# A change to a kernel

A Trainium2 kernel in raw Bass. Each change is traced through the code before it is run; then its result is given, and at the end why.

## The inputs

From the reference program:

~~~python
kernel_name = 'mk_macaron_d1_jaxref_r8_92c561'
_drawn_inputs = setup_inputs
def setup_inputs(seed: int=0):
    np.random.seed(seed)
    _w = jnp.asarray
    def _L0_attn_setup():
        import jax, jax.numpy as jnp
        import numpy as np
        B, L, D_INNER, N_STATE, DT_RANK = (2, 128, 256, 16, 64)
        key = jax.random.key(seed)
        k0, k1, k2, k3 = jax.random.split(key, 4)
        x = jax.random.normal(k0, (B, L, D_INNER), dtype=jnp.float32)
        W_x = jax.random.normal(k1, (DT_RANK + 2 * N_STATE, D_INNER), dtype=jnp.float32) * 0.02
        W_dt = jax.random.uniform(k2, (D_INNER, DT_RANK), minval=-0.1, maxval=0.1, dtype=jnp.float32)
        inv_dt_min = float(np.log(np.expm1(0.001)))
        inv_dt_max = float(np.log(np.expm1(0.1)))
        b_dt = jax.random.uniform(k3, (D_INNER,), minval=inv_dt_min, maxval=inv_dt_max, dtype=jnp.float32)
        A_log = jnp.log(jnp.broadcast_to(jnp.arange(1, N_STATE + 1, dtype=jnp.float32), (D_INNER, N_STATE)))
        D = jnp.ones((D_INNER,), dtype=jnp.float32)
        return {'x': x, 'W_x': W_x, 'W_dt': W_dt, 'b_dt': b_dt, 'A_log': A_log, 'D': D}
    _L0_attn_in = _L0_attn_setup()
    def _L0_ffn_setup():
        import jax, jax.numpy as jnp
        import numpy as np
        SEQ, BS, D, F, E = (128, 2, 256, 256, 8)
        key = jax.random.key(seed)
        ks = jax.random.split(key, 8)
        s = 0.02
        return {'hidden_states': jax.random.normal(ks[0], (SEQ, BS, D), jnp.float32), 'router_w': jax.random.normal(ks[1], (D, E), jnp.float32) * s, 'gate_w': jax.random.normal(ks[2], (E, D, F), jnp.float32) * s, 'up_w': jax.random.normal(ks[3], (E, D, F), jnp.float32) * s, 'down_w': jax.random.normal(ks[4], (E, F, D), jnp.float32) * s, 'shared_gate_w': jax.random.normal(ks[5], (D, F), jnp.float32) * s, 'shared_up_w': jax.random.normal(ks[6], (D, F), jnp.float32) * s, 'shared_down_w': jax.random.normal(ks[7], (F, D), jnp.float32) * s}
    _L0_ffn_in = _L0_ffn_setup()
    _d = {'L0_attn_x': _L0_attn_in['x'], 'L0_attn_W_x': _L0_attn_in['W_x'], 'L0_attn_W_dt': _L0_attn_in['W_dt'], 'L0_attn_b_dt': _L0_attn_in['b_dt'], 'L0_attn_A_log': _L0_attn_in['A_log'], 'L0_attn_D': _L0_attn_in['D'], 'L0_ffn_router_w': _L0_ffn_in['router_w'], 'L0_ffn_gate_w': _L0_ffn_in['gate_w'], 'L0_ffn_up_w': _L0_ffn_in['up_w'], 'L0_ffn_down_w': _L0_ffn_in['down_w'], 'L0_ffn_shared_gate_w': _L0_ffn_in['shared_gate_w'], 'L0_ffn_shared_up_w': _L0_ffn_in['shared_up_w'], 'L0_ffn_shared_down_w': _L0_ffn_in['shared_down_w']}
    _x0 = _d['L0_attn_x']
    _d['L0_attn_x'] = jax.random.normal(jax.random.fold_in(jax.random.key(seed), 1), (4, 512, 256), dtype=_x0.dtype)
    del _x0
    return _d
def setup_inputs(seed=0):
    import zlib
    import numpy as np
    out = dict(_drawn_inputs(seed))
    spreads = {'L0_attn_D': (1.0, 0.2)}
    factors = {'L0_attn_W_x': 4.722,
     'L0_attn_W_dt': 8.0,
     'L0_attn_b_dt': 7.197,
     'L0_attn_A_log': 6.79,
     'L0_ffn_router_w': 8.0,
     'L0_ffn_gate_w': 8.0,
     'L0_ffn_up_w': 8.0,
     'L0_ffn_down_w': 8.0,
     'L0_ffn_shared_gate_w': 4.54,
     'L0_ffn_shared_up_w': 4.483,
     'L0_ffn_shared_down_w': 4.482}
    for name, (base, spread) in spreads.items():
        noise = np.random.default_rng([zlib.crc32(name.encode()), seed]).standard_normal(out[name].shape)
        drawn = base * np.exp(spread * noise) if base else spread * noise
        out[name] = jnp.asarray(drawn.astype(out[name].dtype))
    for name, factor in factors.items():
        out[name] = (out[name] * factor).astype(out[name].dtype)
    return out
~~~

## The kernel

This version passes the check below. Parts that the changes do not touch are left out, as marked.

~~~python
from contextlib import ExitStack
import concourse.bass as bass
from concourse import mybir
ALU = mybir.AluOpType
ACT = mybir.ActivationFunctionType
AX = mybir.AxisListType
F32 = mybir.dt.float32
BF16 = mybir.dt.bfloat16
I32 = mybir.dt.int32
U32 = mybir.dt.uint32
P = 128
LN_EPS = 1e-5
def macaron_kernel(nc, x, w_xT, w_dtT, b_dt, a_log, d_skip, router_w, gate_w, up_w, down_w,
                   sh_gate_w, sh_up_w, sh_down_w, out):
    BATCH, L, D = x.shape
    E, _, F = gate_w.shape
    R = w_dtT.shape[0]
    N = a_log.shape[1]
    KC = D // P
    LT = L // P
    GT = BATCH * LT
    TOK = GT * P
    RUNS = 2
    NR = GT + E - 1
    WIDE = (D + 2, 2 * D + 2)
    XR = 7
    AHEAD = 3
    RING = 4
    TURNS = 3
    STATES = BATCH * N
    BY_DVE = (((2, 2, 2, 1, 1, 2, 2, 2, 0, 0, 0, 1, 0, 1, 0, 1),) + ((1, 1, 2, 1, 1, 2, 2, 2, 0, 0, 0, 1, 0, 1, 0, 1),) * 2
              + ((1, 1, 2, 1, 1, 1, 1, 0, 1, 1, 1, 0, 1, 1, 1, 1),))
# ... lines 33 to 38 stand in the diff
    row_tiles = [t.rearrange("(t p) w -> p t w", p=P) for t in rows]
    rest = nc.dram_tensor("rest", [TOK, D], F32, kind="Internal").ap()
    rest_tiles = rest.rearrange("(t p) d -> p t d", p=P)
    token_out = nc.dram_tensor("token_out", [TOK, D], F32, kind="Internal").ap()
    c_dram = nc.dram_tensor("c_dram", [BATCH, N, L], F32, kind="Internal").ap()
    out_flat = out.rearrange("b l d -> (b l) d")
    token_out_tiles = token_out.rearrange("(t p) d -> p t d", p=P)
    with ExitStack() as ctx:
        def sb(name, shape, dt=F32):
            return ctx.enter_context(nc.sbuf_tensor(name, shape, dt))
        def sem(name):
            return ctx.enter_context(nc.semaphore(name))
        x_sb = sb("x_sb", [P, GT, D])
        xn_no = sb("xn_no", [P, GT, D + 2])
        xnT = sb("xnT", [P, KC, TOK])
# ... lines 54 to 62 stand in the diff
        a_neg = sb("a_neg", [P, KC, N])
        dt_sb = sb("dt_sb", [P, KC, 2 * L])
        dtx_t = sb("dtx_t", [P, 2, LT, D])
        ident = sb("ident", [P, P])
        before = sb("before", [P, P], BF16)
# ... lines 68 to 100 left out
        w_exp = sb("w_exp", [P, KC, L])
        tt = sb("tt", [P, 2, 4, P])
        th = sb("th", [P, 2, F])
        q_sb = sb("q_sb", [P, 2, F])
        h_sb = sb("h_sb", [P, 2, F])
        y_sb = sb("y_sb", [P, 4, D])
        da = sb("da", [P, RING, KC, L])
        hs = sb("hs", [P, RING, KC, L])
        dbx_t = sb("dbx_t", [P, TURNS, LT, D])
        gs = sb("gs", [P, 2, KC, L])
        c_sb = sb("c_sb", [P, RING, L])
        xn = xn_no[:, :, 0:D]
        sh_th = hs[:, 0]
        sh_q = hs[:, 1]
        sh_h = gs
        xr = da[:].rearrange("p u k t -> p (u k t)")[:, 0:XR * WIDE[1]].rearrange("p (u w) -> p u w", u=XR)
        of_place = dbx_t[:, 0].rearrange("p i d -> p (i d)").bitcast(BF16).rearrange("p (i q) -> p i q", i=GT)
# ... lines 118 to 124 stand in the diff
        last = dbx_t[:, 1].rearrange("p i d -> p (i d)").rearrange("p (k t) -> p k t", k=KC)
        pair = [ctx.enter_context(nc.psum_tensor(f"bank{2 * i}", [P, 2, 512], F32)) for i in range(4)]
        bank = [pair[i // 2][:, i % 2, :] for i in range(8)]
        H = bank[0:2]
        T, Y = bank[2], bank[3]
        YA = bank[6:8]
        YS = bank[4:6]
        DBX = (pair[0], pair[2])
        YR = (Y, YS[0])
        SEQ = [b[:, 0:2 * NR].rearrange("p (c j) -> p c j", c=2) for b in (YA[0], T)]
        B_T = Y[:, 0:BATCH * LT * N].rearrange("p (b i n) -> p b i n", b=BATCH, i=LT)
# ... lines 136 to 138 left out
        x_in = [sem(f"x_in{b}") for b in range(BATCH)]
        small_in = sem("small_in")
        a_log_in = sem("a_log_in")
        router_in = sem("router_in")
        shared_in = sem("shared_in")
        experts_in = sem("experts_in")
        consts = sem("consts")
        pool_chain = sem("pool_chain")
        dve_chain = sem("dve_chain")
        ln_stats, ln_rstd, ln_xn, ln_tp, ln_xnT = (sem(f"ln_{s}") for s in ("stats", "rstd", "xn", "tp", "xnT"))
        rt_logits, rt_top, rt_exp, rt_onehot, rt_count, rt_read, rt_expert, rt_score, rt_place, rt_seq, rt_ids = (
            sem(f"rt_{s}") for s in ("logits", "top", "exp", "onehot", "count", "read", "expert", "score", "place", "seq",
                                     "ids"))
        sh_gu, sh_tanh, sh_mul, sh_hidden, sh_y, sh_x = (
            sem(f"sh_{s}") for s in ("gu", "tanh", "mul", "hidden", "y", "x"))
        ff_gu, ff_tanh, ff_mul, ff_hidden, ff_tp, ff_tpc, ff_y, ff_yc = (
            sem(f"ff_{s}") for s in ("gu", "tanh", "mul", "hidden", "tp", "tpc", "y", "yc"))
        ff_in = [sem(f"ff_in{u}") for u in range(XR)]
        rest_in = [sem(f"rest_in{u}") for u in range(XR)]
        ff_out = [sem(f"ff_out{u}") for u in range(4)]
        xn_out = sem("xn_out")
        rest_out = sem("rest_out")
        rows_full = sem("rows_full")
        xr_set = sem("xr_set")
        da_zero = sem("da_zero")
# ... lines 164 to 172 stand in the diff
            sem(f"sc_{s}") for s in ("da", "act", "dve", "dbx", "h", "g", "tp", "x"))
        sc_last = sem("sc_last")
        def pj_bank(b, k):
            return YA[k] if b == 0 else T
        def turn_bank(c, q):
# ... lines 178 to 184 left out
        def states_by(engine, s):
            return sum(engine in (("dve",) if v else ()) + (("act",) if v < LT else ()) for v in sum(BY_DVE, ())[0:s])
        def last_one(s):
            return s == STATES - 1
        def seq(b):
            return slice((b % 2) * L, (b % 2 + 1) * L)
# ... lines 191 to 196 left out
        def _(sp):
            def rows_of(b):
                return slice(b * LT, (b + 1) * LT)
            for b in range(BATCH):
                sp.dma_start(x_sb[:, rows_of(b), :], x_rows[:, rows_of(b), :]).then_inc(x_in[b], 16)
                if b == 0:
                    sp.dma_start(w_rt[:], router_w.rearrange("(k p) e -> p k e", p=P)).then_inc(router_in, 16)
            sp.dma_start(w_gu[:, :, SHARED, 0:F], sh_gate_w.rearrange("(k p) f -> p k f", p=P)).then_inc(shared_in, 16)
            sp.dma_start(w_gu[:, :, SHARED, F:], sh_up_w.rearrange("(k p) f -> p k f", p=P)).then_inc(shared_in, 16)
            sp.dma_start(w_dn[:, :, SHARED, :], sh_down_w.rearrange("(k p) f -> p k f", p=P)).then_inc(shared_in, 16)
            for k in range(KC):
                for w, lo in ((gate_w, 0), (up_w, F)):
                    sp.dma_start(w_gu[:, k, 0:E, lo:lo + F],
# ... lines 210 to 218 stand in the diff
                sp.wait_ge(rt_score, r + 1)
                for b in range(BATCH):
                    sp.dma_start(row_tiles[0][:, rows_of(b), :], xn_no[:, rows_of(b), :]).then_inc(xn_out, 16)
                for b in range(BATCH if r == 1 else 0):
                    sp.dma_start(row_tiles[1][:, rows_of(b), 0:D + 2], xn_no[:, rows_of(b), :]).then_inc(rows_full, 16)
            def rest_rows(b):
                sp.wait_ge(sh_x, GT // 2 + LT // 2 * (b + 1))
                sp.dma_start(rest_tiles[:, rows_of(b), :], x_sb[:, rows_of(b), :]).then_inc(rest_out, 16)
# ... lines 227 to 233 stand in the diff
                if s >= RING:
                    sp.wait_ge(sc_g, s - RING + 1)
                sp.dma_start(c_sb[:, s % RING, :], c_dram[s // N, s % N:s % N + 1, :].to_broadcast([P, L])).then_inc(c_in[s % RING], 16)
            xn_rows(0)
            for u in range(4):
                sp.wait_ge(ff_out[u], 16 * uses(u))
            for b in range(BATCH):
                sp.dma_start(xn[:, rows_of(b), :], token_out_tiles[:, rows_of(b), :]).then_inc(back_in[b], 16)
# ... lines 242 to 249 left out
            for u in range(4):
                sp.wait_ge(ff_out[u], 16 * uses(u) * RUNS)
        @block.gpsimd
        def _(pool):
            chain = [0]
            def link(ins):
                chain[0] += 1
                ins.then_inc(pool_chain, 1)
                pool.wait_ge(pool_chain, chain[0])
            nc.gpsimd.memset(ident[:], 0.0)
# ... lines 260 to 267 left out
            nc.gpsimd.iota(tile_one[:], [[1, GT]], base=1, channel_multiplier=0, allow_small_or_imprecise_dtypes=True)
            nc.gpsimd.iota(col_no[:], [[1, P]], base=0, channel_multiplier=0, allow_small_or_imprecise_dtypes=True)
            link(nc.gpsimd.iota(part_no[:], [[0, 1]], base=0, channel_multiplier=1, allow_small_or_imprecise_dtypes=True))
            nc.gpsimd.affine_select(out=ident[:], in_=ident[:], compare_op=ALU.not_equal, fill=1.0, base=0,
                                    pattern=[[-1, P]], channel_multiplier=1)
# ... lines 273 to 278 stand in the diff
                link(nc.gpsimd.tensor_scalar(var_eps[:, tiles], mv[:, tiles, 1], 1.0, LN_EPS, ALU.mult, ALU.add))
                nc.gpsimd.tensor_tensor(rstd[:, tiles], var_eps[:, tiles], neg_half[:], ALU.pow).then_inc(ln_rstd, 1)
            def normalise(c, b):
                pool.wait_ge(ln_rstd, BATCH * c + b + 1)
                for i in range(LT * b, LT * (b + 1)):
                    nc.gpsimd.tensor_scalar(xn[:, i], x_sb[:, i, :], mv[:, i, 0:1], rstd[:, i:i + 1],
                                            ALU.subtract, ALU.mult).then_inc(ln_xn, 1)
            def experts(r):
                rows_back = (token_out, out_flat)[r]
                def gather(j, lo, hi, source, done):
                    u = j % XR
                    nc.gpsimd.indirect_dma_start(
                        out=xr[:, u, lo:hi], out_offset=None, in_=source,
# ... lines 292 to 301 left out
                if r == 1:
                    pool.wait_ge(rest_out, 16 * BATCH)
                    for j in range(XR):
                        gather(j, WIDE[0], WIDE[1], rest, rest_in)
# ... lines 306 to 317 left out
            def combine(b):
                pool.wait_ge(sh_x, LT // 2 * (b + 1))
                pool.wait_ge(back_in[b], 16)
                tiles = slice(LT * b, LT * (b + 1))
                nc.gpsimd.tensor_tensor(x_sb[:, tiles], xn[:, tiles], x_sb[:, tiles], ALU.add).then_inc(back_x, 1)
            def scan(b):
                for n in range(N):
# ... lines 325 to 331 left out
                    nc.gpsimd.tensor_tensor(gs[:, s % 2], hs[:, s % RING], c_sb[:, s % RING].unsqueeze(1).to_broadcast([P, KC, L]),
# ... lines 333 to 339 left out
                        rstd_of(2, b - 1)
                        if b < BATCH - 1:
                            normalise(2, b - 1)
            for b in range(BATCH):
                rstd_of(0, b)
# ... lines 345 to 351 stand in the diff
            for b in range(BATCH - 1):
                rstd_of(1, b)
            normalise(1, BATCH - 2)
            for b in range(BATCH):
                scan(b)
# ... lines 357 to 359 left out
        def _(act):
            def ln_copy(c, q):
                act.wait_ge(ln_tp, (GT // 2) * c + q + 1)
                src = turn_bank(c, q).rearrange("p (i k t) -> p i k t", i=2, k=KC)
                dst = xnT[:, :, 2 * q * P:(2 * q + 2) * P].rearrange("p k (i t) -> p i k t", i=2)
                nc.scalar.activation(dst, src, ACT.Copy).then_inc(ln_xnT, 1)
# ... lines 366 to 368 left out
            def shared_tanh(r, b, fo):
# ... lines 370 to 373 left out
                nc.scalar.activation(sh_th[:, u % 2], shared_banks(r, b, fo)[0], ACT.Tanh, scale=0.5).then_inc(sh_tanh, 1)
            def routed(r):
                def tanh(j):
# ... lines 377 to 379 left out
                    nc.scalar.activation(th[:, j % 2], H[j % 2][:, 0:F], ACT.Tanh, scale=xr[:, j % XR, D:D + 1]).then_inc(ff_tanh, 1)
                def copy(j, lo=0, hi=4):
                    act.wait_ge(ff_tp, (NR + 2) * r + j + 2)
                    nc.scalar.activation(tt[:, (j + 1) % 2, lo:hi], T[:, lo * P:hi * P].rearrange("p (a t) -> p a t", t=P),
                                         ACT.Copy).then_inc(ff_tpc, 1)
                copy(-1, lo=2)
                for j in range(NR):
                    tanh(j)
                    copy(j, lo=2 if j == 0 else 0, hi=2 if j == NR - 1 else 4)
                copy(NR, hi=2)
            def route(r):
                act.wait_ge(rt_top, r + 1)
                nc.scalar.activation(score[:, 0], top[:], ACT.Exp, scale=-1.0).then_inc(rt_exp, 1)
            def project_copy(b):
                act.wait_ge(pj_all, b + 1)
# ... lines 395 to 415 stand in the diff
                for k in range(KC):
                    nc.scalar.activation(da[:, s % RING, k, 1:L], dt_sb[:, k, seq(s // N)][:, 1:L], ACT.Exp,
                                         scale=a_neg[:, k, s % N:s % N + 1]).then_inc(sc_da, 1)
            def outer(s):
                b, n = divmod(s, N)
# ... lines 421 to 425 left out
                act.wait_ge(pj_btc, b + 1)
                act.wait_ge(pj_dtx, 2 * b + (mine + 1) // 2)
                for i in range(mine):
                    step = nc.scalar.activation(dbx_t[:, s % TURNS, i, :], dtx_t[:, b % 2, i, :], ACT.Copy, scale=b_t[:, b, i, n:n + 1])
                step.then_inc(sc_act, 1)
            def ahead(s):
                if s % N == 0:
                    act.wait_ge(pj_dt, KC * (s // N + 1))
                decay(s)
                outer(s)
            def scan(b):
                more = b + 1 < BATCH
                for n in range(N):
                    if N * b + n + AHEAD < STATES:
                        ahead(N * b + n + AHEAD)
                    if b == 1 and n == 0:
# ... lines 442 to 453 stand in the diff
                    if b == 0 and n == 15:
                        ln_copy(1, 6)
                    turn = 13 if more else 10
                    if b > 0 and n in (turn, turn + 1):
                        ln_copy(2, 2 * (b - 1) + n - turn)
# ... lines 459 to 464 left out
            routed(0)
            act.wait_ge(a_log_in, 16)
            nc.scalar.activation(a_exp[:], a_in[:], ACT.Exp).then_inc(a_ready, 1)
            act.wait_ge(a_ready, 1)
            nc.scalar.activation(a_neg[:], a_exp[:], ACT.Copy, scale=-1.0).then_inc(a_ready, 1)
# ... lines 470 to 479 stand in the diff
            ln_copies(1, 1)
            act.wait_ge(a_ready, 2)
            ahead(0)
            ln_copy(1, 4)
            for s in range(1, AHEAD):
# ... lines 485 to 499 left out
        def _(pe):
            def ln_transposes(c, q):
                pe.wait_ge(ln_xn, GT * c + 2 * q + 2)
                if c == 2:
                    pe.wait_ge(ln_xnT, (GT // 2) * c + q)
                    pe.wait_ge(pj_dtx, 2 * min(q // 2 + 3, BATCH))
                elif c == 1:
                    if q == 0:
                        pe.wait_ge(sh_hidden, 6)
                    if q == 6:
                        pe.wait_ge(pj_copy, 3)
                    if q >= 2:
                        pe.wait_ge(ln_xnT, GT // 2 + q)
                elif q >= 2:
                    pe.wait_ge(ln_xnT, q - 1)
                dst = turn_bank(c, q)
                for i in range(2):
                    for k in range(KC):
                        last = nc.tensor.transpose(dst[:, (i * KC + k) * P:(i * KC + k + 1) * P],
                                                   xn[:, 2 * q + i, k * P:(k + 1) * P], ident[:])
# ... lines 520 to 523 left out
            def route(r, b):
# ... lines 525 to 528 left out
                for i in range(LT * b, LT * (b + 1)):
                    for k in range(KC):
                        last = nc.tensor.matmul(LG[r][:, i, :], xnT[:, k, i * P:(i + 1) * P], w_rt[:, k, :],
# ... lines 532 to 545 left out
            def shared_down(r, b, halves=(0, 1)):
# ... lines 547 to 551 left out
                if (r, b) == (0, 3):
                    pe.wait_ge(pj_dtx, 2)
                elif (r, b) == (1, 0):
                    pe.wait_ge(sc_x, KC * BATCH)
                for q in (2 * b + h for h in halves):
                    if q >= 2 and (r, b) != (0, 3):
                        pe.wait_ge(sh_x, (GT // 2) * r + q - 1)
                    for i in range(2):
                        for k in range(KC):
                            t = (2 * q + i) % LT
                            last = nc.tensor.matmul(shared_out(r, q)[:, i * D:(i + 1) * D], hidden_rows(r, b)[:, k, t * P:(t + 1) * P],
                                                    w_dn[:, k, SHARED, :], start=(k == 0), stop=(k == KC - 1))
                    last.then_inc(sh_y, 1)
            def shared_gate_up(r, b, fo):
                if (r, b, fo) == (0, 3, 1):
                    pe.wait_ge(sh_x, 6)
                elif (r, b) == (1, 0):
                    pe.wait_ge(sc_h, STATES - 1 + fo)
                elif b > 0:
# ... lines 571 to 577 left out
                for w, dst in zip((0, F), shared_banks(r, b, fo)):
                    for k in range(KC):
                        last = nc.tensor.matmul(dst, w_gu[:, k, SHARED, w + fo * P:w + (fo + 1) * P],
                                                xnT[:, k, b * L:(b + 1) * L], start=(k == 0), stop=(k == KC - 1))
                last.then_inc(sh_gu, 1)
            def routed(r):
# ... lines 584 to 592 left out
                def turn(j):
                    if j >= 0:
                        pe.wait_ge(ff_tpc, (NR + 2) * r + j + 1)
                    if j >= 1:
                        pe.wait_ge(ff_hidden, NR * r + j)
                        for k in range(KC):
                            last = nc.tensor.transpose(T[:, k * P:(k + 1) * P], h_sb[:, (j - 1) % 2, k * P:(k + 1) * P], ident[:])
                    if j + 1 < NR:
                        u = (j + 1) % XR
                        pe.wait_ge(ff_in[u], 16 * (xr_uses(u) * r + (j + 1) // XR + 1))
                        for k in range(KC):
                            last = nc.tensor.transpose(T[:, (2 + k) * P:(3 + k) * P], xr[:, u, k * P:(k + 1) * P], ident[:])
                    last.then_inc(ff_tp, 1)
                def down(j):
# ... lines 607 to 610 left out
                    elif j == 1:
                        pe.wait_ge(sh_x, (4, GT)[r])
                    for k in range(KC):
                        last = nc.tensor.matmul(YR[j % 2][:, 0:D], tt[:, j % 2, k], w_dn[:, k, bass.ds(e, 1), :].squeeze(1),
# ... lines 615 to 628 left out
                down(NR - 1)
            def project(b):
                lo = b * L
                pe.wait_ge(ln_xnT, GT // 2 + 2 * b + 2)
                if b > 0:
# ... lines 634 to 640 stand in the diff
                if b == 0:
                    pe.wait_ge(sh_hidden, 6)
# ... lines 643 to 649 stand in the diff
                if b > 0 and k > 0:
# ... lines 651 to 657 stand in the diff
                    pe.wait_ge(pj_dtx, 2 * b + h)
                dst = YA[h] if b == 0 else T
                for i in range(2):
                    for k in range(KC):
                        lo = (b % 2) * L + (2 * h + i) * P
                        mm = nc.tensor.transpose(dst[:, (i * KC + k) * P:(i * KC + k + 1) * P], dt_sb[:, k, lo:lo + P], ident[:])
                mm.then_inc(pj_tp, 1)
            def turn_dbx(s):
                if s >= 2:
                    pe.wait_ge(sc_h, s - 1)
                elif s == 0:
# ... lines 669 to 673 left out
                for k in range(KC):
                    for i in range(LT):
                        mm = nc.tensor.transpose(DBX[s % 2][:, k, i * P:(i + 1) * P], dbx_t[:, s % TURNS, i, k * P:(k + 1) * P], ident[:])
                mm.then_inc(sc_dbx, 1)
            def add(s):
                if s == 0:
                    pe.wait_ge(sh_x, GT // 2)
                elif s % N == 0:
# ... lines 682 to 684 left out
                for k in range(KC):
# ... lines 686 to 688 left out
                    for i in range(LT):
                        mm = nc.tensor.matmul(YA[k][:, i * P:(i + 1) * P], products[:, k, i * P:(i + 1) * P], ident[:],
                                              start=(s % N == 0 and i == 0), stop=(s % N == N - 1), is_transpose=True, skip_group_check=True)
                mm.then_inc(sc_tp, 1)
            def skip(b):
                lo = b * L
                if b == 0:
                    pe.wait_ge(consts, 1 + KC)
                for k in range(KC):
                    for i in range(LT):
                        nc.tensor.matmul(YA[k][:, i * P:(i + 1) * P], xnT[:, k, lo + i * P:lo + (i + 1) * P], d_diag[:, k, :],
                                         start=False, stop=False, skip_group_check=True)
            def scan(b):
                more = b + 1 < BATCH
                for n in range(N):
                    s = N * b + n
                    if more and n == 4:
                        project_bt(b + 1)
                    if not more and n in ROUTES:
# ... lines 708 to 710 left out
                    if s == 0:
                        shared_down(0, 3, (1,))
                        ln_transposes(1, 5)
                        project(1)
                    if last_one(s):
# ... lines 716 to 728 stand in the diff
                    if (b, n) in ((0, 13), (1, N - 1)):
                        project(b + 2)
                    if b == 0 and n in (14, 15):
                        ln_transposes(1, n - 8)
            pe.wait_ge(consts, 1)
            for _ in range(14):
                nc.tensor.matmul(YA[1][:, 0:P], ident[:], ident[:], start=True, stop=True)
# ... lines 736 to 747 left out
            shared_down(0, 0)
            sequence(0)
            shared_gate_up(0, 1, 1)
            shared_down(0, 1)
            routed(0)
# ... lines 753 to 759 stand in the diff
                project_z(0, k)
            project_bt(0)
            for fo in range(KC):
                shared_gate_up(0, 3, fo)
            ln_transposes(1, 2)
            for h in range(2):
                turn_dt(0, h)
# ... lines 767 to 773 left out
            add(STATES - 1)
# ... lines 775 to 793 left out
        def _(dve):
            chain = [0]
            def link(ins):
                chain[0] += 1
                ins.then_inc(dve_chain, 1)
                dve.wait_ge(dve_chain, chain[0])
            def stats_of(c, b):
                for i in range(LT * b, LT * (b + 1)):
                    last = nc.vector.bn_stats(stats[:, i], x_sb[:, i, :])
                link(last)
# ... lines 804 to 806 left out
            def normalise(c, b):
                dve.wait_ge(ln_stats, BATCH * c + b + 1)
                dve.wait_ge(ln_rstd, BATCH * c + b + 1)
                for i in range(LT * b, LT * (b + 1)):
                    nc.vector.tensor_scalar(xn[:, i], x_sb[:, i, :], mv[:, i, 0:1], rstd[:, i:i + 1],
                                            ALU.subtract, ALU.mult).then_inc(ln_xn, 1)
            def shared_hidden(r, b, fo):
# ... lines 814 to 816 left out
                nc.vector.scalar_tensor_tensor(out=sh_q[:, fo], in0=sh_th[:, fo], scalar=1.0, in1=gate,
                                               op0=ALU.add, op1=ALU.mult).then_inc(sh_mul, 1)
                dve.wait_ge(sh_mul, u + 1)
                nc.vector.tensor_tensor(hidden_rows(r, b)[:, fo], sh_q[:, fo], up, ALU.mult).then_inc(sh_hidden, 1)
            def route(r):
# ... lines 822 to 824 left out
                link(nc.vector.tensor_tensor(is_top[:], LG[r], top[:].unsqueeze(2).to_broadcast([P, GT, E]), ALU.is_equal))
                e_row = e_less[:].unsqueeze(1).to_broadcast([P, GT, E])
                link(nc.vector.tensor_tensor(cand[:], is_top[:], e_row, ALU.mult))
                link(nc.vector.tensor_reduce(first[:], cand[:], AX.X, ALU.min))
# ... lines 829 to 835 left out
                link(nc.vector.tensor_scalar(score[:, 1], score[:, 0], 1.0, None, ALU.add))
                link(nc.vector.reciprocal(score[:, 2], score[:, 1]))
                nc.vector.tensor_scalar(xn_no[:, :, D], score[:, 2], 0.5, None, ALU.mult)
                nc.vector.scalar_tensor_tensor(out=xn_no[:, :, D + 1], in0=score[:, 2], scalar=0.25, in1=score[:, 2],
# ... lines 840 to 845 left out
                link(nc.vector.tensor_tensor_scan(upto[:].rearrange(flat), keep[:].rearrange(flat),
                                                  COUNT.rearrange(flat), 0.0, ALU.mult, ALU.add))
                nc.vector.tensor_tensor(slot_m[:, 0], upto[:], COUNT, ALU.subtract)
                link(nc.vector.tensor_tensor(over[:], upto[:, :, GT - 1:GT].to_broadcast([P, E, GT]),
                                             tile_first[:].unsqueeze(1).to_broadcast([P, E, GT]), ALU.is_gt))
                nc.vector.tensor_tensor(slot_m[:, 1], slot_m[:, 0], RANK, ALU.add).then_inc(rt_read, 1)
                link(nc.vector.tensor_reduce(n_tiles[:], over[:], AX.X, ALU.add))
                link(nc.vector.tensor_tensor_scan(tiles_upto[:], ones_e[:], n_tiles[:], 0.0, ALU.mult, ALU.add))
                link(nc.vector.tensor_tensor(start_e[:, 0], tiles_upto[:], n_tiles[:], ALU.subtract))
                link(nc.vector.tensor_scalar(start_e[:, 1], start_e[:, 0], float(P), None, ALU.mult))
                link(nc.vector.tensor_tensor(slot_m[:, 2], slot_m[:, 1], start_e[:, 1].unsqueeze(2).to_broadcast([P, E, GT]), ALU.add))
                link(nc.vector.tensor_tensor(slot_m[:, 3], slot_m[:, 2], onehot[:], ALU.mult))
                link(nc.vector.tensor_reduce(slot_f[:], slot_m[:, 3].rearrange("p e i -> p i e"), AX.X, ALU.add))
                shared_hidden(*((0, 0, 1), (1, 2, 0))[r])
                link(nc.vector.tensor_scalar(place[:, 0], slot_f[:], 1.0 / P, -(P / 2 - 0.5) / P, ALU.mult, ALU.add))
                link(nc.vector.tensor_scalar(place[:, 1], place[:, 0], 1.5 * 2.0 ** 23, -1.5 * 2.0 ** 23, ALU.add, ALU.add))
                link(nc.vector.scalar_tensor_tensor(out=place[:, 2], in0=place[:, 1], scalar=-float(P), in1=slot_f[:],
                                                    op0=ALU.mult, op1=ALU.add))
                link(nc.vector.tensor_tensor(here, tile_no[:].unsqueeze(1).to_broadcast([P, GT, NR]),
# ... lines 865 to 867 left out
                for half in range(2):
                    some = slice(half * GT // 2, (half + 1) * GT // 2)
# ... lines 870 to 872 left out
                link(nc.vector.tensor_tensor(past, tiles_upto[:].unsqueeze(1).to_broadcast([P, NR, E]),
                                             tile_no[:].unsqueeze(2).to_broadcast([P, NR, E]), ALU.is_le))
                link(nc.vector.tensor_reduce(expert_f[:], past, AX.X, ALU.add))
                nc.vector.tensor_scalar(expert[:], expert_f[:], float(E - 1), None, ALU.min).then_inc(rt_expert, 1)
            def row_ids(r):
                dve.wait_ge(rt_seq, r + 1)
                link(nc.vector.tensor_scalar(row_f[:, 0], SEQ[r][:, 0], float(P), -float(P), ALU.mult, ALU.add))
                link(nc.vector.tensor_tensor(row_f[:, 1], row_f[:, 0], SEQ[r][:, 1], ALU.add))
                link(nc.vector.tensor_scalar(row_f[:, 0], row_f[:, 1], 0.0, float(2 * TOK), ALU.is_lt, ALU.mult))
                nc.vector.tensor_tensor(row_token[:], row_f[:, 1], row_f[:, 0], ALU.add).then_inc(rt_ids, 1)
            def shared_result(r, b, halves=(0, 1)):
                for q in (2 * b + h for h in halves):
                    dve.wait_ge(sh_y, (GT // 2) * r + q + 1)
                    rows = x_sb[:, 2 * q:2 * q + 2]
                    nc.vector.scalar_tensor_tensor(out=rows, in0=shared_out(r, q).rearrange("p (i d) -> p i d", i=2), scalar=0.25,
                                                   in1=rows, op0=ALU.mult, op1=ALU.add).then_inc(sh_x, 1)
            def routed(r):
                def hidden(j):
                    u = j % 2
                    dve.wait_ge(ff_tanh, NR * r + j + 1)
                    nc.vector.scalar_tensor_tensor(out=q_sb[:, u], in0=th[:, u], scalar=1.0, in1=H[u][:, 0:F],
                                                   op0=ALU.add, op1=ALU.mult).then_inc(ff_mul, 1)
# ... lines 895 to 898 left out
                def result(j):
# ... lines 900 to 905 left out
                    if r == 0:
                        nc.vector.tensor_scalar(y_sb[:, u], YR[j % 2][:, 0:D], xr[:, j % XR, D + 1:D + 2], None,
                                                ALU.mult).then_inc(ff_yc, 1)
                    else:
                        nc.vector.scalar_tensor_tensor(out=y_sb[:, u], in0=YR[j % 2][:, 0:D], scalar=xr[:, j % XR, D + 1:D + 2],
                                                       in1=xr[:, j % XR, D + 2:], op0=ALU.mult, op1=ALU.add).then_inc(ff_yc, 1)
# ... lines 912 to 917 left out
            def combine(b):
                dve.wait_ge(sh_x, LT // 2 * (b + 1))
                dve.wait_ge(back_in[b], 16)
                tiles = slice(LT * b, LT * (b + 1))
                nc.vector.tensor_tensor(x_sb[:, tiles], xn[:, tiles], x_sb[:, tiles], ALU.add).then_inc(back_x, 1)
            def project_bt(b):
# ... lines 924 to 943 stand in the diff
                nc.vector.tensor_tensor(dtx_t[:, b % 2, 2 * h:2 * h + 2, :], src, xn[:, LT * b + 2 * h:LT * b + 2 * h + 2, :],
                                        ALU.mult).then_inc(pj_dtx, 1)
            def outer(s):
                b, n = divmod(s, N)
                mine = BY_DVE[b][n]
# ... lines 949 to 952 left out
                if n == 0:
                    dve.wait_ge(pj_dtx, 2 * (b + 1))
                if b == BATCH - 1:
                    dve.wait_ge(rt_logits, BATCH + sum(p + 3 <= n for p in ROUTES))
                nc.vector.tensor_tensor(dbx_t[:, s % TURNS, LT - mine:, :], dtx_t[:, b % 2, LT - mine:, :],
                                        B_T[:, b, LT - mine:, n:n + 1].to_broadcast([P, mine, D]), ALU.mult).then_inc(sc_dve, 1)
            def scan(b):
                more = b + 1 < BATCH
                for n in range(N):
# ... lines 962 to 971 left out
                    nc.vector.tensor_tensor_scan(hs[:, s % RING].rearrange(flat), da[:, s % RING].rearrange(flat),
                                                 DBX[s % 2][:, :, :].rearrange(flat), 0.0, ALU.mult, ALU.add).then_inc(sc_h, 1)
# ... lines 974 to 978 left out
                    if not more and n == 5:
                        normalise(2, b - 1)
                    if b > 0 and n == 1:
                        add_y(b - 1)
                    if b > 0 and n == 2:
                        dve.wait_ge(sc_x, KC * b)
# ... lines 985 to 994 stand in the diff
                dve.wait_ge(sc_h, STATES)
                dve.wait_ge(c_in[(STATES - 1) % RING], 16 * ((STATES - 1) // RING + 1))
                dve.wait_ge(sc_dbx, STATES)
                for k in range(KC):
                    nc.vector.tensor_tensor(last[:, k], hs[:, (STATES - 1) % RING, k], c_sb[:, (STATES - 1) % RING],
                                            ALU.mult).then_inc(sc_last, 1)
            def add_y(b):
                dve.wait_ge(sc_tp, N * (b + 1))
                for k in range(KC):
                    rows = x_sb[:, b * LT:(b + 1) * LT, k * P:(k + 1) * P]
                    nc.vector.tensor_tensor(rows, rows, YA[k].rearrange("p (i d) -> p i d", i=LT), ALU.add).then_inc(sc_x, 1)
# ... lines 1006 to 1011 left out
            dve.wait_ge(consts, 1)
            route(0)
            shared_hidden(0, 1, 0)
            row_ids(0)
            shared_result(0, 0)
# ... lines 1017 to 1023 stand in the diff
            dve.wait_ge(back_x, 1)
            stats_of(1, 0)
            combine(1)
            normalise(1, 0)
            dve.wait_ge(back_x, 2)
# ... lines 1029 to 1035 left out
            for k in range(KC):
                project_w(0, k)
            for k in range(KC):
                project_dt(0, k)
# ... lines 1040 to 1064 left out
_NAMES = ['x', 'W_x', 'W_dt', 'b_dt', 'A_log', 'D', 'router_w', 'gate_w', 'up_w', 'down_w',
          'shared_gate_w', 'shared_up_w', 'shared_down_w']
def kernel(**inputs):
# ... lines 1068 to 1072 left out
    for name in _NAMES:
# ... lines 1074 to 1077 left out
        if name in ("b_dt", "D"):
# ... lines 1079 to 1087 left out
~~~

## The check

Each version is built for the chip and then run in the instruction-level simulator with its race detector on. The run must end, and the outputs must be finite and agree with the reference within bounds. A version can fail by a data race, a semaphore race, a deadlock, NaN or inf, wrong values, a read of memory that it has not written, or a refusal by the build. The simulator fills memory that was never written with NaN and refuses most reads of bytes that still belong to an earlier tile. The race detector takes semaphore waits and drains, with what follows from them, as order. Queue order serves between TensorE's matmuls and transposes, except in the row-tile case below; on another engine it does not order a compute instruction's write after an earlier compute instruction's read, whatever the distance. It also counts as data races, when nothing orders them, two engines on one PSUM bank and 32-partition quadrant, reads included; two matmuls from different row tiles of one tiling mode into one bank and quadrant; and two Pool instructions in which different Q7 cores both read or both write the same 16 partitions, the cores being counted from each operand's start partition. A wait on an engine's compute instruction covers its earlier compute instructions. Most reads of SBUF or PSUM bytes last written under another tensor's name are refused, padding included.

## Change 1, to the kernel above

~~~diff
--- before.py
+++ after.py
@@ -33,6 +33,8 @@
     ROUTES = (4, 8, 13)
     DRAINS = (10, 16, 19)
     SHARED = E
+    B_ROW, C_ROW = P - 2 * N, P - N
+    assert R + 1 <= B_ROW
     assert D == F == KC * P and L == 512 and GT == 16 and E == 8 and NR == 23 and N == 16
     x_rows = x.rearrange("b l d -> (b l) d").rearrange("(t p) d -> p t d", p=P)
     rows = [nc.dram_tensor(f"rows{r}", [TOK, WIDE[r]], F32, kind="Internal").ap() for r in range(RUNS)]
@@ -54,9 +56,9 @@
         w_gu = sb("w_gu", [P, KC, E + 1, 2 * F])
         w_dn = sb("w_dn", [P, KC, E + 1, D])
         w_rt = sb("w_rt", [P, KC, E])
-        w_x = sb("w_x", [P, KC, R + 2 * N])
-        w_dt = sb("w_dt", [R, D])
-        b_sb = sb("b_sb", [P, KC])
+        w_x = sb("w_x", [P, KC, P])
+        w_dt = sb("w_dt", [R + 1, D])
+        one_row = sb("one_row", [P, 1])
         d_sb = sb("d_sb", [P, KC])
         a_in = sb("a_in", [P, KC, N])
         a_exp = sb("a_exp", [P, KC, N])
@@ -118,7 +120,7 @@
         here = dbx_t[:, 2].rearrange("p i d -> p (i d)")[:, 0:GT * NR].rearrange("p (i j) -> p i j", i=GT)
         ids = dbx_t[:, 1].rearrange("p i d -> p (i d)").bitcast(BF16)[:, 0:GT * 2 * NR].rearrange("p (i c j) -> p i c j", i=GT, c=2)
         log_w = tt[:].rearrange("p u a t -> p u (a t)")
-        proj = th[0:R + 2 * N].rearrange("p u f -> p (u f)")
+        proj = th[:].rearrange("p u f -> p (u f)")
         d_diag = q_sb[:, 0].rearrange("p (k t) -> p k t", k=KC)
         b_t = h_sb[:, 0].rearrange("p (b i n) -> p b i n", b=BATCH, i=LT)
         sg_h = y_sb[:].rearrange("p a d -> p (a d)").rearrange("p (k t) -> p k t", k=KC)
@@ -164,9 +166,9 @@
         back_in = [sem(f"back_in{b}") for b in range(BATCH)]
         back_x = sem("back_x")
         a_ready = sem("a_ready")
-        pj_all, pj_copy, pj_bt, pj_btc, pj_z, pj_abs, pj_max, pj_exp, pj_w, pj_rest, pj_ln, pj_sum, pj_dt, pj_tp, pj_dtx = (
-            sem(f"pj_{s}") for s in ("all", "copy", "bt", "btc", "z", "abs", "max", "exp", "w", "rest", "ln", "sum", "dt", "tp",
-                                     "dtx"))
+        pj_all, pj_copy, pj_bt, pj_btc, pj_z, pj_abs, pj_exp, pj_u, pj_rest, pj_max, pj_ln, pj_dt, pj_tp, pj_dtx = (
+            sem(f"pj_{s}") for s in ("all", "copy", "bt", "btc", "z", "abs", "exp", "u", "rest", "max", "ln", "dt", "tp", "dtx"))
+        w_pad = sem("w_pad")
         c_rows = sem("c_rows")
         c_in = [sem(f"c_in{u}") for u in range(RING)]
         sc_da, sc_act, sc_dve, sc_dbx, sc_h, sc_g, sc_tp, sc_x = (
@@ -210,9 +212,12 @@
                                  w[:, k * P:(k + 1) * P, :].rearrange("e p f -> p e f")).then_inc(experts_in, 16)
                 sp.dma_start(w_dn[:, k, 0:E, :],
                              down_w[:, k * P:(k + 1) * P, :].rearrange("e p f -> p e f")).then_inc(experts_in, 16)
-            sp.dma_start(w_x[:], w_xT.rearrange("(k p) r -> p k r", p=P)).then_inc(small_in, 16)
-            sp.dma_start(w_dt[:], w_dtT).then_inc(small_in, 16)
-            sp.dma_start(b_sb[:], b_dt).then_inc(small_in, 16)
+            w_x_rows = w_xT.rearrange("(k p) r -> p k r", p=P)
+            sp.dma_start(w_x[:, :, 0:R], w_x_rows[:, :, 0:R]).then_inc(small_in, 16)
+            sp.dma_start(w_x[:, :, B_ROW:], w_x_rows[:, :, R:]).then_inc(small_in, 16)
+            sp.dma_start(w_dt[0:R, :], w_dtT).then_inc(small_in, 16)
+            sp.dma_start(w_dt[R:R + 1, :].rearrange("o (k p) -> o k p", k=KC),
+                         b_dt.rearrange("p (o k) -> o k p", o=1), allow_slow_non_contiguous=True).then_inc(small_in, 16)
             sp.dma_start(d_sb[:], d_skip).then_inc(small_in, 16)
             sp.dma_start(a_in[:], a_log.rearrange("(k p) n -> p k n", p=P)).then_inc(a_log_in, 16)
             def xn_rows(r):
@@ -227,7 +232,7 @@
                 sp.dma_start(row_tiles[1][:, rows_of(b), D + 2:], x_sb[:, rows_of(b), :]).then_inc(rows_full, 16)
             def rows_out(b):
                 sp.wait_ge(pj_copy, b + 1)
-                sp.dma_start(c_dram[b], proj[R + N:]).then_inc(c_rows, 16)
+                sp.dma_start(c_dram[b], proj[C_ROW:]).then_inc(c_rows, 16)
             def c_load(s):
                 if s % N == 0:
                     sp.wait_ge(c_rows, 16 * (s // N + 1))
@@ -273,6 +278,9 @@
             nc.gpsimd.affine_select(out=before[:], in_=before[:], compare_op=ALU.is_gt, fill=0.0, base=0,
                                     pattern=[[1, P]], channel_multiplier=-1)
             nc.gpsimd.memset(keep[:, :, 0:1], 0.0).then_inc(consts, 1)
+            nc.gpsimd.memset(w_x[:, :, R:B_ROW], 0.0)
+            link(nc.gpsimd.memset(one_row[:], 0.0))
+            nc.gpsimd.memset(one_row[R:R + 1, :], 1.0).then_inc(w_pad, 1)
             def rstd_of(c, b):
                 tiles = slice(b * LT, (b + 1) * LT)
                 pool.wait_ge(ln_stats, BATCH * c + b + 1)
@@ -345,7 +353,7 @@
             nc.gpsimd.memset(xr, 0.0).then_inc(xr_set, 1)
             experts(0)
             nc.gpsimd.memset(da[:, :, :, 0:1], 0.0).then_inc(da_zero, 1)
-            pool.wait_ge(small_in, 16 * 4)
+            pool.wait_ge(small_in, 16 * 5)
             pool.wait_ge(consts, 1)
             for k in range(KC):
                 nc.gpsimd.tensor_scalar(d_diag[:, k, :], ident[:], d_sb[:, k:k + 1], None, ALU.mult).then_inc(consts, 1)
@@ -395,21 +403,23 @@
                 if b > 0:
                     act.wait_ge(c_rows, 16 * b)
                     act.wait_ge(pj_bt, b)
-                nc.scalar.activation(proj, pj_bank(b, 0)[0:R + 2 * N, :], ACT.Copy).then_inc(pj_copy, 1)
+                nc.scalar.activation(proj, pj_bank(b, 0), ACT.Identity, bias=one_row[:]).then_inc(pj_copy, 1)
             def project_abs(b, k):
                 act.wait_ge(pj_z, KC * b + k + 1)
                 if b > 0:
-                    act.wait_ge(pj_rest, KC * b)
-                nc.scalar.activation(w_exp[:, k], pj_bank(b, k), ACT.Abs, bias=b_sb[:, k:k + 1]).then_inc(pj_abs, 1)
-                nc.scalar.activation(dt_sb[:, k, seq(b)], pj_bank(b, k), ACT.Relu, bias=b_sb[:, k:k + 1]).then_inc(pj_max, 1)
-            def project_exp(b):
-                act.wait_ge(pj_abs, KC * (b + 1))
-                nc.scalar.activation(w_exp[:], w_exp[:], ACT.Exp, scale=-1.0).then_inc(pj_exp, 1)
+                    act.wait_ge(pj_rest, KC * (b - 1) + k + 1)
+                nc.scalar.activation(w_exp[:, k], pj_bank(b, k), ACT.Abs).then_inc(pj_abs, 1)
+                act.wait_ge(pj_abs, KC * b + k + 1)
+                nc.scalar.activation(w_exp[:, k], w_exp[:, k], ACT.Exp, scale=-1.0).then_inc(pj_exp, 1)
+            def project_u(b, k):
+                act.wait_ge(pj_exp, KC * b + k + 1)
+                nc.scalar.activation(dt_sb[:, k, seq(b)], w_exp[:, k], ACT.Copy, bias=1.0).then_inc(pj_u, 1)
             def project_ln(b):
-                act.wait_ge(pj_exp, b + 1)
+                act.wait_ge(pj_exp, KC * (b + 1))
                 if b > 0:
-                    act.wait_ge(pj_sum, KC * b)
-                nc.scalar.activation(log_w, w_exp[:], ACT.Ln, bias=1.0).then_inc(pj_ln, 1)
+                    act.wait_ge(pj_dt, KC * b)
+                for k in (range(KC) if b == 0 else (slice(0, KC),)):
+                    nc.scalar.activation(log_w[:, k], w_exp[:, k], ACT.Ln, bias=1.0).then_inc(pj_ln, 1)
             def decay(s):
                 if s >= RING:
                     act.wait_ge(sc_h, s - RING + 1)
@@ -442,12 +452,11 @@
                         ln_copy(1, 7)
                     if more and b != 1 and n == 0:
                         project_copy(b + 1)
-                    late = int(b == 0)
-                    if more and n in (1 + late, 2 + late):
-                        project_abs(b + 1, n - 1 - late)
-                    if more and n == 3 + late:
-                        project_exp(b + 1)
-                    if more and n == 4 + late:
+                    for k in range(KC):
+                        if more and n == ((1, 5), (2, 5))[b == 0][k]:
+                            project_abs(b + 1, k)
+                            project_u(b + 1, k)
+                    if more and n == 6:
                         project_ln(b + 1)
                     if b == 0 and n == 14:
                         project_copy(2)
@@ -470,10 +479,10 @@
             for fo in range(KC):
                 shared_tanh(0, 2, fo)
             ln_copies(1, 0)
+            act.wait_ge(w_pad, 1)
             project_copy(0)
             for k in range(KC):
                 project_abs(0, k)
-            project_exp(0)
             project_ln(0)
             for fo in range(KC):
                 shared_tanh(0, 3, fo)
@@ -634,7 +643,7 @@
                     pe.wait_ge(ln_xnT, (GT // 2 + 6, GT // 2 + 6, GT + 2)[b - 1])
                     pe.wait_ge(pj_dtx, 2 * b)
                 for k in range(KC):
-                    mm = nc.tensor.matmul(pj_bank(b, 0)[0:R + 2 * N, :], w_x[:, k, :], xnT[:, k, lo:lo + L], start=(k == 0), stop=(k == KC - 1))
+                    mm = nc.tensor.matmul(pj_bank(b, 0), w_x[:, k, :], xnT[:, k, lo:lo + L], start=(k == 0), stop=(k == KC - 1))
                 mm.then_inc(pj_all, 1)
             def project_bt(b):
                 pe.wait_ge(pj_copy, b + 1)
@@ -643,7 +652,7 @@
                 else:
                     pe.wait_ge(sc_dve, states_by("dve", N * (b - 1) + 4 + 3))
                 for i in range(LT):
-                    mm = nc.tensor.transpose(B_T[:, b, i, :], proj[R:R + N, i * P:(i + 1) * P], ident[R:R + N, R:R + N])
+                    mm = nc.tensor.transpose(B_T[:, b, i, :], proj[B_ROW:C_ROW, i * P:(i + 1) * P], ident[B_ROW:C_ROW, B_ROW:C_ROW])
                 mm.then_inc(pj_bt, 1)
             def project_z(b, k):
                 pe.wait_ge(pj_copy, b + 1)
@@ -651,7 +660,7 @@
                     pe.wait_ge(pj_max, KC * b + k)
                 if (b, k) == (2, 0):
                     pe.wait_ge(ln_xnT, GT)
-                nc.tensor.matmul(pj_bank(b, k), w_dt[:, k * P:(k + 1) * P], proj[0:R], start=True, stop=True).then_inc(pj_z, 1)
+                nc.tensor.matmul(pj_bank(b, k), w_dt[:, k * P:(k + 1) * P], proj[0:R + 1], start=True, stop=True).then_inc(pj_z, 1)
             def turn_dt(b, h):
                 pe.wait_ge(pj_dt, KC * (b + 1))
                 if b > 0 and h > 0:
@@ -716,13 +725,13 @@
                         shared_gate_up(1, 0, 0)
                     if s > 0:
                         add(s - 1)
-                    late = int(b == 0)
-                    if more and n in (late, late + 1):
-                        project_z(b + 1, n - late)
+                    for k in range(KC):
+                        if more and n == ((0, 4), (1, 4))[b == 0][k]:
+                            project_z(b + 1, k)
                     if n == 3:
                         skip(b)
-                    if more and n in (8, 10):
-                        turn_dt(b + 1, (n - 8) // 2)
+                    if more and n in (9, 11):
+                        turn_dt(b + 1, (n - 9) // 2)
                     turn = 12 if more else 9
                     if b > 0 and n in (turn, turn + 1):
                         ln_transposes(2, 2 * (b - 1) + n - turn)
@@ -753,7 +762,8 @@
             for fo in range(KC):
                 shared_gate_up(0, 2, fo)
             shared_down(0, 2)
-            pe.wait_ge(small_in, 16 * 4)
+            pe.wait_ge(small_in, 16 * 5)
+            pe.wait_ge(w_pad, 1)
             ln_batch(1, 0)
             project(0)
             for k in range(KC):
@@ -924,20 +934,21 @@
                 dve.wait_ge(pj_bt, b + 1)
                 nc.vector.tensor_copy(b_t[:, b], B_T[:, b]).then_inc(pj_btc, 1)
             def project_w(b, k):
-                if k == 0:
-                    dve.wait_ge(pj_exp, b + 1)
-                    dve.wait_ge(pj_max, KC * (b + 1))
-                elif b > 0:
-                    dve.wait_ge(pj_dt, KC * b + 1)
-                nc.vector.tensor_scalar(pj_bank(b, k), w_exp[:, k], 1.0, -1.0, ALU.add, ALU.add).then_inc(pj_w, 1)
-                dve.wait_ge(pj_w, KC * b + k + 1)
-                nc.vector.tensor_tensor(pj_bank(b, k), w_exp[:, k], pj_bank(b, k), ALU.subtract).then_inc(pj_rest, 1)
+                dt = dt_sb[:, k, seq(b)]
+                if b == 0:
+                    dve.wait_ge(pj_exp, k + 1)
+                    nc.vector.tensor_scalar(dt, w_exp[:, k], 1.0, None, ALU.add).then_inc(pj_u, 1)
+                dve.wait_ge(pj_u, KC * b + k + 1)
+                nc.vector.scalar_tensor_tensor(out=dt, in0=dt, scalar=-1.0, in1=w_exp[:, k],
+                                               op0=ALU.add, op1=ALU.subtract).then_inc(pj_rest, 1)
+                dve.wait_ge(pj_rest, KC * b + k + 1)
+                nc.vector.scalar_tensor_tensor(out=dt, in0=pj_bank(b, k), scalar=0.0, in1=dt,
+                                               op0=ALU.max, op1=ALU.subtract).then_inc(pj_max, 1)
             def project_dt(b, k):
-                dve.wait_ge(pj_ln, b + 1)
-                dve.wait_ge(pj_rest, KC * b + k + 1)
-                nc.vector.tensor_tensor(pj_bank(b, k), log_w[:, k], pj_bank(b, k), ALU.add).then_inc(pj_sum, 1)
-                dve.wait_ge(pj_sum, KC * b + k + 1)
-                nc.vector.tensor_tensor(dt_sb[:, k, seq(b)], pj_bank(b, k), dt_sb[:, k, seq(b)], ALU.add).then_inc(pj_dt, 1)
+                dve.wait_ge(pj_max, KC * b + (k + 1 if b == 0 else KC))
+                dve.wait_ge(pj_ln, k + 1 if b == 0 else KC + b)
+                nc.vector.tensor_tensor(dt_sb[:, k, seq(b)], log_w[:, k], dt_sb[:, k, seq(b)],
+                                        ALU.add).then_inc(pj_dt, 1 if b == 0 else KC)
             def project_dtx(b, h):
                 dve.wait_ge(pj_tp, 2 * b + h + 1)
                 src = (YA[h] if b == 0 else T).rearrange("p (i d) -> p i d", i=2)
@@ -985,10 +996,10 @@
                         stats_of(2, b - 1)
                     if more and n == 4:
                         project_bt(b + 1)
-                    if more and n in (5, 7):
-                        project_w(b + 1, (n - 5) // 2)
-                    if more and n in (6, 8):
-                        project_dt(b + 1, (n - 6) // 2)
+                    if more and n in (3, 6):
+                        project_w(b + 1, (n - 3) // 3)
+                    if more and n == 8:
+                        project_dt(b + 1, slice(0, KC))
                     if more and n in (10, 12):
                         project_dtx(b + 1, (n - 10) // 2)
             def last_product():
@@ -1017,7 +1028,7 @@
             shared_hidden(0, 1, 1)
             shared_result(0, 1)
             routed(0)
-            dve.wait_ge(small_in, 16 * 4)
+            dve.wait_ge(small_in, 16 * 5)
             for fo in range(KC):
                 shared_hidden(0, 2, fo)
             combine(0)
~~~

### Trace

1. The diff, hunk by hunk.
- `B_ROW, C_ROW` = 96, 112 (P=128, N=16); R=64, so the assert reads 65 <= 96.
- `w_x` becomes [128, 2, 128], `w_dt` [65, 256], `b_sb` goes, `one_row` [128, 1] is new.
- `proj` covers all 128 partitions of `th`.
- Semaphores: `pj_w` and `pj_sum` go, `pj_u` and `w_pad` come.
- Loads: `w_x` in two DMAs, `w_dt[0:64]`, `b_dt` into `w_dt[64:65]`; `small_in` gets five increments.
- `rows_out` stores `proj[112:]`.
- Pool: memsets of `w_x[:, :, 64:96]` and `one_row`, then `w_pad`.
- Pool, PE and DVE wait for `small_in` at 80.
- ACT: `project_copy` is Identity with bias `one_row`; Abs and Exp per k; new `project_u`; Ln per k for b=0; new scan positions; a wait on `w_pad`.
- PE: `project` writes 128 partitions; `project_bt` transposes `proj[96:112]`; `project_z` contracts 65 rows; `turn_dt` moves to n=9, 11.
- DVE: `project_w` and `project_dt` rewritten; new scan positions.

2. Loads. Increments of `small_in`: two for `w_x`, one for `w_dt[0:R]`, one for the bias row, one for `d_sb`: 5 x 16 = 80, equal to `16 * 5` at all three waits. `a_in` counts on `a_log_in`. The second DMA moves `w_x_rows[:, :, 64:96]`, 32 columns, into columns 96:128, also 32. `b_dt` is [128, 2], as the old `b_sb` shows; the view "o k p" puts element (p, k) at column k*128+p of row 64, which matches `w_dt[:, k * P:(k + 1) * P]`. The strided side is in DRAM, giving 256 single-element descriptors, and the SBUF side stays on one partition.

3. Pool memsets. `w_x[:, :, 64:96]` is disjoint from both DMA ranges. `link(memset(one_row[:], 0.0))` is waited on before `memset(one_row[64:65], 1.0)`, so the two writes are ordered. The increment of `w_pad` sits on the last memset and covers the earlier ones. PE waits `w_pad >= 1` before `project(0)`, ACT before `project_copy(0)`. Every byte of `w_x` and `one_row` has a writer before its first read.

4. Values in `proj`. The matmul output row r is column r of `w_x` against `xnT`: rows 0:64 are the dt ranks, rows 64:96 are zero, rows 96:112 are B, rows 112:128 are C. The bias makes row 64 all ones, so the 65-row matmul adds `b_dt`. For softplus, with e = exp(-|z|): u = 1+e, then (u-1)-e, then max(z,0) minus that, then plus ln(1+e). The old form was ln + (e - ((e+1)-1)) + relu, which is the same sum.

5. Is the new transpose legal? `transpose(B_T[:, b, i, :], proj[96:112, ...], ident[96:112, 96:112])` moves both SBUF operands from start partition 64 to 96, 16 rows each. The Trainium skill, page "TensorE: Matmul & The Clock Gate", states that the tile position follows the operands' start partitions at 0, 32, 64 or 96, and lists a four-tile row packing that uses 96. The same page notes a hardware fault for quadrant 3, but in its table of column groups; the output here starts at PSUM partition 0. Both operands start at 96, so the row position agrees. What the builder itself accepts is not printed.

6. Row tiles on bank `Y`. `B_T` is in bank 3. All sixteen transposes use row tile 96. Every one moved together, so no pair of different row tiles of the 32-row mode meets in that bank. `project_z` with K=65 starts at partition 0 and spans three quadrants, a full-height operand start like `project`.

7. Wider `proj` against `th`. `project_copy(0)` now writes `th[96:128]` too. Its earlier readers are the DVE `hidden(j)` reads of `th[:, u]` over all partitions; any wait that ordered rows 0:96 covers the same instructions. For b>0, `c_rows >= 16*b` and `pj_bt >= b` cover the readers of C and B. The `project_z(b-1, k)` reads of `proj[0:65]` are covered because ACT waited on `pj_z` in `project_abs(b-1, k)`.

8. Batch 0, banks `YA[0]`, `YA[1]`. ACT: Abs(0) after `pj_z >= 1`, Exp(0) after `pj_abs >= 1`, likewise k=1, so `pj_exp` = 2. DVE k=0 waits `pj_exp >= 1` and reads bank 6 while ACT may read bank 7: different banks. DVE k=1 waits `pj_exp >= 2`, after Abs(1). `pj_u` reaches 1, 2 from DVE; `pj_rest` and `pj_max` reach 2. Ln runs twice, `pj_ln` = 2; `project_dt(0, k)` waits `pj_max >= k+1`, `pj_ln >= k+1`; `pj_dt` = 2. `turn_dt(0, h)` overwrites `YA[h]` after `pj_dt >= 2`, which follows both max reads.

9. Batch 1, in `scan(0)`, single bank `T`. PE n=1: `project_z(1, 0)` after `pj_copy >= 2`. ACT n=2: waits `pj_z >= 3`, `pj_rest >= 1` (the last DVE read of `w_exp[:, 0]`), Abs, Exp, then `project_u` gives `pj_u` = 3. The write of `w_exp[:, 0]` after the Ln reads of batch 0 is ordered: `ahead(0)` waited `pj_dt >= 2`, which follows `pj_ln >= 2`. DVE n=3: waits `pj_u >= 3`, after Abs, so its read of `T` is apart from ACT's; `pj_max` = 3. PE n=4: `pj_max >= KC*b+k` = 3, met. ACT n=5: `pj_z >= 4`, `pj_u` = 4. ACT n=6: Ln after `pj_exp >= 4`, `pj_dt >= 2`; `pj_ln` = 3. DVE n=6: `pj_max` = 4. DVE n=8: `pj_max >= 4`, `pj_ln >= KC + b` = 3, `pj_dt` rises by 2 to 4. PE n=9: `turn_dt(1, 0)` needs 4. All counts meet.

10. Can two engines' increments of `pj_u` be confused? ACT's first one follows `project_copy(1)`'s batch work and `pj_rest >= 1`; it also follows `ahead(0)` with `pj_dt >= 2`, which comes after both DVE increments. The order is fixed.

11. Batches 2 and 3. `pj_ln` = 4, 5 against `KC + b` = 4, 5; `pj_dt` = 6, 8 in steps of 2, and the printed waits are multiples of KC. `project_u(2, k)` writes `dt_sb` half 0, last read by `decay` of batch 0 on ACT and `turn_dt(0)`. At n=1 of `scan(1)` ACT has run `decay(19)` with `sc_h >= 16`; the scan of s=15 reads `da` written by `decay(15)`, through waits in lines left out. `outer` waited on `pj_dtx`, which follows `turn_dt`. The old Relu wrote the same bytes at n=1, 2.

12. Deadlock? `ahead(16)` at ACT n=13 needs `pj_dt >= 4`, given at DVE n=8. PE n=4 needs DVE n=3, which needs ACT n=2, which needs PE n=1; ACT's `ahead` runs three states early, so DVE is not held. ACT n=5 needs PE n=4, with `decay(8)` needing `sc_h >= 5`, reachable. `turn_dt(h=1)` at n=11 waits `pj_dtx >= 2b+1` from DVE n=10, whose input came at PE n=9. The `turn_dbx` placement is left out. `ln_transposes(2, ..)` at n=12 waits `pj_dtx` = 2(b+2), given at DVE n=12 after PE n=11. No cycle forms.

13. Weighing. No printed line gives a fault. The riskiest new access is the PE transpose at partition 96, which the tile-position rule allows, then the DVE read of `T`, closed by `dve.wait_ge(pj_u, KC * b + k + 1)` and `pe.wait_ge(pj_max, KC * b + k)`. The forecast is a pass, with a refusal by the build as the main remaining risk.

Verdict before the run: it passes the check (chance of passing: 57 in 100).

### Result

The version failed with a data race.

~~~text
RaceCondition: Serialization hazard (Pool instruction with Q7 core 0 writing SBUF partitions 64-79 then Pool instruction with Q7 core 4 writing SBUF partitions 64-79): the earlier instruction is Pool instruction #23 and engine Pool is only synchronized with Pool instructions through #22 when the current instruction issues; two Q7 cores both reading, or both writing, the same 16 SBUF partitions at the same time can corrupt data and hang the Pool engine (seen on trn2 hardware). Make the Pool engine wait for the earlier instruction's completion before it issues the current one.
Earlier instruction:
I-269 :  PL Memset wait:S[pool_chain]>=2 out=[dt.float32@one_row_set+64:[[1, 1], [1, 1]]] mode=Const constant=1065353216  update:S[w_pad]++1
Current instruction:
I-271 :  PL TensorScalarPtr wait:S[ln_stats]>=1 out=[dt.float32@var_eps_set:[[16, 128], [1, 4]]] in=[dt.float32@mv_set+1:[[32, 128], [2, 4]], 1, 0.00001] op0=AluOpType.mult reverse0=False op1=AluOpType.add reverse1=False apply_transpose=False is_tensor_scalar_addr=False is_scalar_tensor_tensor=False is_tensor_tensor_scan=False negate_second_output=False  update:S[pool_chain]++1
~~~

## Trying a fix

The message pairs Pool instruction #23, the Memset of `one_row` at partition 64 that raises `w_pad`, with the first `var_eps` instruction of `rstd_of`. Q7 cores are counted from the operand's start partition, so `one_row[R:R + 1, :]` with R = 64 gives partitions 64-79 to core 0, while the `var_eps` write starts at partition 0 and gives them to core 4. The `link` before #23 covers Pool only through #22, and `ln_stats` comes from DVE, so nothing orders the two cores. The added memset at partition 64 sets this off; step 3 ordered it only after its predecessor. Pool must see its completion before any later Pool write. The existing `w_pad` increment serves, and one wait directly behind it covers every successor. No other printed Pool compute operand starts off partition 0.

~~~diff
--- before.py
+++ after.py
@@ -282,4 +282,5 @@
             link(nc.gpsimd.memset(one_row[:], 0.0))
             nc.gpsimd.memset(one_row[R:R + 1, :], 1.0).then_inc(w_pad, 1)
+            pool.wait_ge(w_pad, 1)
             def rstd_of(c, b):
                 tiles = slice(b * LT, (b + 1) * LT)
~~~

Pool then issues nothing after the memset of partition 64 until it has completed, so cores 0 and 4 cannot write partitions 64-79 together. `w_pad` still ends at 1, the `pool_chain` counts stay as they were, and the memset depends on no other engine, so no cycle forms. The risk is a second fault behind the first: the moved positions on bank `T`, the in-place `dt_sb` steps or a left-out wait. Their printed counts meet, so a pass is likelier than not. Chance of passing: 80 in 100.

The patched version passed the check.

The pass confirms that `pool.wait_ge(w_pad, 1)` orders later Pool work after the offset memset, and no second fault showed; the patched version was not run on a chip. It cures the fault and gives up only Pool's overlap with that memset. A wait before the `var_eps` write in `rstd_of` would also serve. "`ln_stats` comes from DVE" rests on left-out lines. "Before any later Pool write" is too broad: for this memset, the rule concerns only writes to those 16 partitions by a different core.

## Why change 1 failed

The check's rule goes by partitions, not by tensors: two Pool instructions in which different Q7 cores both read, or both write, the same 16 partitions need a wait or a drain between them. The printed Pool operands of the passing kernel start at partition 0, so there the cores agree.

The message says such pairs can corrupt data and hang Pool, as seen on trn2. The failing version was not run on a chip.

The trace in hindsight. Step 3 went wrong. It paired the new memset only with the instruction before it: "so the two writes are ordered". It then checked the readers on PE and ACT. It assumed that a Pool write needs order only against accesses to the same bytes, and it never looked at the next Pool instruction, although the check's text lists the rule and the slice's start could be read from the diff.

Step 13's "No printed line gives a fault" is therefore false. The risk it ranked first, the transpose at partition 96, did not materialise: the patched version keeps that transpose and passed. The semaphore counts of steps 2, 8, 9 and 12 recount correctly.

To carry over. When a change adds or moves a Pool compute instruction with an operand that starts at another partition than those of other Pool instructions, count the Q7 cores from each operand's start and compare them with the Pool instructions before and after it, whatever tensors they touch. Where different cores both read, or both write, the same 16 partitions, check that Pool is made to wait for the earlier instruction before it issues the later one. A wait by another engine gives that order only if Pool in turn waits for something that follows it.
